# A change to a kernel

A Trainium2 kernel in raw Bass. Each change is traced through the code before it is run; then its result is given, and at the end why.

## The inputs

The reference program's inputs, by name, type and shape:

~~~text
x: float32 [625, 1024]
src: int32 [20625]
dst: int32 [20625]
edge_type_8: int32 [20625]
L0_gnn_weight: float32 [8, 1024, 1024]
L0_gnn_root: float32 [1024, 1024]
L0_gnn_bias: float32 [1024]
L0_gnn_w_gate: float32 [2048, 1024]
L0_gnn_b_gate: float32 [1024]
L0_ffn_weight_int8: int8 [1024, 1024]
L0_ffn_weight_scale: float32 [1024, 1]
L0_ffn_bias: float32 [1024]
L1_gnn_W: float32 [1024, 1024]
L1_gnn_b: float32 [1024]
L1_ffn_router_w: float32 [1024, 8]
L1_ffn_w1: float32 [8, 1024, 256]
L1_ffn_b1: float32 [8, 256]
L1_ffn_w2: float32 [8, 256, 1024]
L1_ffn_b2: float32 [8, 1024]
L1_ffn_sw1: float32 [1024, 256]
L1_ffn_sb1: float32 [256]
L1_ffn_sw2: float32 [256, 1024]
L1_ffn_sb2: float32 [1024]
~~~

## The kernel

This version passes the check below. Parts that the changes do not touch are left out, as marked.

~~~python
from contextlib import ExitStack
import numpy as np
import concourse.bass as bass
from concourse import mybir
F32 = mybir.dt.float32
F32R = mybir.dt.float32r
BF16 = mybir.dt.bfloat16
I32 = mybir.dt.int32
I8 = mybir.dt.int8
ALU = mybir.AluOpType
ACT = mybir.ActivationFunctionType
AX = mybir.AxisListType.X
N, D, R, E = 625, 1024, 8, 20625
P, C = 125, 5
NPAD = 626
HV = ((0, 314), (314, 312))
RI = R * N
TILES = 162
TG = 9
DUMMY = N * RI
ACCN = 128 * 24416
NACC = 2
CAP = 196
EPS = 1e-5
MAGIC = 12582912.0
RT = 10
SW = 2048
NHE = 3
NB = 8
KPACE = 4
ZPER = 4
class Queue:
    def __init__(self, sem):
        self.sem, self.n, self.items = sem, 0, []
    def __call__(self, fn, *waits, inc=True):
        self.items.append((waits, fn, (self.sem, 1) if inc else None))
        if inc:
            self.n += 1
        return (self.sem, self.n)
    def dma(self, sem, fn, *waits):
        self.items.append((waits, fn, (sem[0], 16)))
        sem[1] += 16
        return (sem[0], sem[1])
    def wait(self, *waits):
        self.items.append((waits, None, None))
    def emit(self, eng):
        seen = {}
# ... lines 48 to 56 left out
def gnn_ffn_kernel(nc, x, src, dst, typ, w_root, w_rel, w_gate, w_gnn, w_e1, w_e2, w_s1, w_s2, w_int8,
                   rbias, gbias, wscale, fbias, nbias, router, b1, b2, out):
    hd = nc.dram_tensor("h_scratch", (R, 2, P, C * 512), F32, kind="Internal").ap()
    xnd = nc.dram_tensor("xn_scratch", (P, C * D), F32, kind="Internal").ap()
    zxd = nc.dram_tensor("zx_scratch", (2, P, C * 512), F32, kind="Internal").ap()
    keyd = nc.dram_tensor("key_scratch", (TILES, 128), F32, kind="Internal").ap()
    accd = [nc.dram_tensor(f"adj_scratch{i}", (ACCN, 1), F32, kind="Internal").ap() for i in range(NACC)]
    x_v = x.rearrange("(c p) d -> p c d", p=P)
    out_v = out.rearrange("(c p) d -> p c d", p=P)
    with ExitStack() as ctx:
        def sb(name, shape, dt, where=ctx):
            return where.enter_context(nc.sbuf_tensor(name, shape, dt))
        def sem(name):
            return ctx.enter_context(nc.semaphore(name))
        def dsem(name):
            return [sem(name), 0]
        PE, DV, AC, PO, SP = (Queue(sem(f"done_{n}")) for n in ("pe", "dve", "act", "pool", "sp"))
        xTh = sb("xTh", [128, 8, NPAD], F32R)
        xTl = sb("xTl", [128, 8, NPAD], F32R)
        U = sb("U", [P, C, D], F32)
        stage = sb("stage", [128, 2, SW], F32)
        rh = sb("rh", [128, RT, 512], F32R)
        rl = sb("rl", [128, RT, 512], F32R)
        AT = sb("AT", [P, C, N], F32R)
        BA = sb("BA", [P, D], F32)
        BB = sb("BB", [P, D], F32)
        ident = sb("ident", [128, 128], F32)
        identb = sb("identb", [128, 128], BF16)
        onesf = sb("onesf", [128, 128], F32)
        ones2 = sb("ones2", [P, 2], F32R)
        st = sb("st", [P, C, 2, 6], F32)
        mv = sb("mv", [P, C, 2], F32)
        sm = sb("sm", [P, 8, C], F32)
        rc = sb("rc", [P, R, C], F32)
        epst = sb("epst", [P, 1], F32)
        deg = sb("deg", [P, 4, C], F32)
        zsc = sb("zsc", [P, 1], F32)
        qs = sb("qs", [P, 8], F32)
        triu = sb("triu", [128, 128], F32)
        wt8 = sb("wt8", [P, 8], F32)
        W8a = sb("W8a", [128, 4, D // 4], I32)
        ps = ctx.enter_context(nc.psum_tensor("ps", [128, NB, 512], F32))
        ph1 = ExitStack()
        He = sb("He", [P, NHE, 512], F32, ph1)
        crow = sb("crow", [1, N], F32, ph1)
# ... lines 102 to 104 left out
        Ar = sb("Ar", [P, 2, C, N], F32R, ph1)
        ph1.close()
        ph0 = ExitStack()
        sb("hole0", [P, NHE, 512], F32, ph0)
# ... lines 109 to 112 left out
        KR = sb("KR", [128, 2, TG * 128], F32, ph0)
        EQ = sb("EQ", [128, TG, 128], BF16, ph0)
# ... lines 115 to 121 left out
        Z = sb("Z", [128, 1526], F32, ph0)
        ph0.close()
        ph3 = ExitStack()
        uTh = sb("uTh", [128, 8, NPAD], F32R, ph3)
        uTl = sb("uTl", [128, 8, NPAD], F32R, ph3)
        sb("hole3", [P, 2 * C * D - 16 * NPAD], F32, ph3)
        X = sb("X", [P, C, D], F32, ph3)
        xch = sb("xch", [P, D], F32, ph3)
        ph3.close()
        ph4 = ExitStack()
        Wb = sb("Wb", [128, 8, D], BF16, ph4)
        xq = sb("xq", [P, C, D], BF16, ph4)
        xqT = sb("xqT", [128, 8, N], BF16, ph4)
        ph4.close()
        ph4 = ExitStack()
        sb("hole4", [128, 3 * C * D], F32, ph4)
        W8b = sb("W8b", [128, 4, D // 4], I32, ph4)
        ph4.close()
        ph5 = ExitStack()
        gh = sb("gh", [P, C, D], F32R, ph5)
        gl = sb("gl", [P, C, D], F32R, ph5)
        ph5.close()
        ph6 = ExitStack()
        hm = sb("hm", [128, 2, 2, NPAD], F32, ph6)
# ... lines 146 to 155 left out
        MK = sb("MK", [P, 2, C, 8], F32, ph6)
# ... lines 157 to 165 left out
        def bank():
            while turn[0] % NB in held:
                turn[0] += 1
            b = turn[0] % NB
            turn[0] += 1
            held.add(b)
            return b, readers[b]
        def free(b, *tokens):
            held.discard(b)
            readers[b] = tokens
        groups, tile_group = [], []
        s_ld = [dsem("s_ld0"), dsem("s_ld1")]
        loaded, nload = [], [0]
        used, nsplit, ntile, done_tiles = {}, [0], [0], [0]
        hi_done, lo_done = [], []
        def add_group(src_ap, n, rows, waits):
            for t in range(n):
                tile_group.append((len(groups), t))
            groups.append((src_ap, n, rows, waits))
        def load_group():
            g = nload[0]
            if g >= len(groups):
                return
            src_ap, n, rows, waits = groups[g]
            before = ()
            if g >= 2:
                last = max(i for i, (gg, _) in enumerate(tile_group) if gg == g - 2)
                before = (hi_done[last], lo_done[last])
            loaded.append(SP.dma(s_ld[g % 2], lambda e, g=g: e.dma_start(stage[0:rows, g % 2, 0:n * 512], src_ap),
                                 *before, *waits()))
            nload[0] += 1
            if g >= 3:
                zero_some(ZPER)
        def split_tile():
            i = nsplit[0]
            if i >= len(tile_group):
                return
            g, t = tile_group[i]
            rows, n = groups[g][2], groups[g][1]
            s = stage[0:rows, g % 2, t * 512:(t + 1) * 512]
            h, l = rh[0:rows, i % RT, :], rl[0:rows, i % RT, :]
            free_slot = (used[i - RT],) if i >= RT else ()
            a = AC(lambda e: e.copy(h, s), loaded[g], *free_slot)
            b = DV(lambda e: e.tensor_tensor(l, s, h.bitcast(F32), ALU.subtract), a)
            hi_done.append(a)
            lo_done.append(b)
            nsplit[0] += 1
            if t == n - 1:
                load_group()
        def split_ahead():
            while done_tiles[0] in used:
                done_tiles[0] += 1
            while nsplit[0] < min(done_tiles[0] + RT, len(tile_group)):
                split_tile()
        def next_tile():
            split_ahead()
            i = ntile[0]
            ntile[0] += 1
            return i, rh[:, i % RT, :], rl[:, i % RT, :], lo_done[i]
        no = lambda: ()
        h_stored = {}
        for q in range(4):
            add_group(w_root[q], 4, 128, no)
        for q in range(4 * R):
            add_group(w_rel[q], 4, 128, no)
        for hf in range(2):
# ... lines 232 to 237 left out
        for hf in range(2):
# ... lines 239 to 246 left out
        for n in range(9):
            if n < 8:
                add_group(w1_of(order[n + 1]), 4, 128, no)
            add_group(w2_of(order[n]), 4, 128, no)
        t_ones = PO(lambda e: e.memset(onesf[:], 1.0))
        t_z = PO(lambda e: e.memset(Z[:], 0.0))
        t_id = PO(lambda e: e.affine_select(out=ident[:], in_=onesf[:], pattern=[[-1, 128]], compare_op=ALU.is_equal,
                                            fill=0.0, base=0, channel_multiplier=1), t_ones)
        t_tri = PO(lambda e: e.affine_select(out=tri[:], in_=onesf[:], pattern=[[-1, 128]], compare_op=ALU.is_gt,
                                             fill=0.0, base=0, channel_multiplier=1), t_ones)
        t_dum = PO(lambda e: e.iota(dum[:], pattern=[[0, 1]], base=DUMMY, channel_multiplier=1,
                                    allow_small_or_imprecise_dtypes=True))
        t_triu = PO(lambda e: e.affine_select(out=triu[:], in_=onesf[:], pattern=[[1, 128]], compare_op=ALU.is_gt,
                                              fill=0.0, base=0, channel_multiplier=-1), t_ones)
        t_wt8 = PO(lambda e: e.iota(wt8[:], pattern=[[-1, 8]], base=8, channel_multiplier=0,
                                    allow_small_or_imprecise_dtypes=True))
        t_eps = DV(lambda e: e.memset(epst[:], EPS))
        t_o2 = DV(lambda e: e.tensor_copy(ones2[:], onesf[0:P, 0:2]), t_ones)
        t_idb = DV(lambda e: e.tensor_copy(identb[:], ident[:]), t_id)
        t_zsc = DV(lambda e: e.memset(zsc[:], 0.0))
        t_pad = [AC(lambda e, t=t: e.activation(t[:, :, N:NPAD], onesf[:, 0:8].unsqueeze(2), ACT.Copy, scale=0.0), t_ones)
                 for t in (xTh, xTl)]
        s_x = [dsem(f"s_x{c}") for c in range(C)]
        t_x = [SP.dma(s_x[c], lambda e, c=c: e.dma_start(U[:, c, :], x_v[:, c, :])) for c in range(C)]
        s_e = dsem("s_e")
        t_erz = [DV(lambda e, i=i: e.memset(er[i][:], 0)) for i in range(3)]
        s_key = dsem("s_key")
        for i, a in enumerate((src, dst, typ)):
            AC.dma(s_e, lambda e, i=i, a=a: e.dma_start(er[i][:, 0, :], a[0:10368].rearrange("(p q) -> p q", q=128)),
                   t_erz[i])
            AC.dma(s_e, lambda e, i=i, a=a: e.dma_start(er[i][0:80, 1, :], a[10368:20608].rearrange("(p q) -> p q", q=128)))
            t_e = AC.dma(s_e, lambda e, i=i, a=a: e.dma_start(er[i][80:81, 1, 0:17], a[20608:20625].rearrange("(p q) -> p q", q=17)))
        s_b = [dsem("s_ba"), dsem("s_bb")]
# ... lines 280 to 282 left out
        load_group()
        s_z = dsem("s_z")
        zeros = [(accd[i].rearrange("(p a b) o -> p a (b o)", p=128, a=16), a) for i in range(NACC) for a in range(16)]
        t_zero = (s_z[0], 16 * len(zeros))
        def zero_some(n):
            for v, a in zeros[:n]:
                SP.dma(s_z, lambda e, v=v, a=a: e.dma_start(v[:, a, :], Z[:]), t_z)
            del zeros[:n]
        class Norm:
            def __init__(self, source, dst, th, tl, after=()):
                self.source, self.dst, self.th, self.tl, self.after = source, dst, th, tl, after
                self.t_stat, self.t_norm, self.t_turn, self.t_pe = {}, {}, {}, {}
            def stats(self, c, hf, *ready):
                src = self.source[:, c, hf * 512:(hf + 1) * 512]
                self.t_stat[c, hf] = DV(lambda e: e.bn_stats(st[:, c, hf, :], src), *ready)
            def norm(self, c, *ready):
                t = DV(lambda e: e.bn_aggr(mv[:, c, :], st[:, c, :, :].rearrange("p a b -> p (a b)")),
                       self.t_stat[c, 0], self.t_stat[c, 1])
                var = mv[:, c, 1:2]
                s, y, a = (sm[:, i, c:c + 1] for i in range(3))
                t = AC(lambda e: e.activation(s, var, ACT.Sqrt, bias=epst[:, 0:1]), t, t_eps)
                t = DV(lambda e: e.reciprocal(y, s), t)
                t = DV(lambda e: e.scalar_tensor_tensor(out=a, in0=var, scalar=EPS, in1=y, op0=ALU.add, op1=ALU.mult), t)
                t = DV(lambda e: e.scalar_tensor_tensor(out=a, in0=a, scalar=-0.5, in1=y, op0=ALU.mult, op1=ALU.mult), t)
                t = DV(lambda e: e.scalar_tensor_tensor(out=sm[:, 3, c:c + 1], in0=a, scalar=1.5, in1=y, op0=ALU.add, op1=ALU.mult), t)
                self.t_norm[c] = DV(lambda e: e.tensor_scalar(self.dst[:, c, :], self.source[:, c, :], mv[:, c, 0:1],
                                                              sm[:, 3, c:c + 1], ALU.subtract, ALU.mult), t, *ready)
            def turn(self, c, *ready):
                self.t_turn[c], self.t_pe[c] = turn_chunk(self.dst, self.th, self.tl, c,
                                                          ready or (self.t_norm[c],), self.after)
        def turn_chunk(source, th, tl, c, ready, after=()):
            for q in range(2):
                b, w = bank()
                def go(e, q=q, b=b):
                    for j in range(4):
                        k = 4 * q + j
                        ins = e.transpose(ps[:, b, j * P:(j + 1) * P], source[:, c, k * 128:(k + 1) * 128], ident[0:P, 0:P])
                    return ins
                t = PE(go, *ready, *w, t_id)
                pv = ps[:, b, 0:4 * P].rearrange("p (k n) -> p k n", k=4)
                h = th[:, 4 * q:4 * q + 4, c * P:(c + 1) * P]
                l = tl[:, 4 * q:4 * q + 4, c * P:(c + 1) * P]
                a = AC(lambda e, h=h, pv=pv: e.copy(h, pv), t, *after)
                d = DV(lambda e, h=h, l=l, pv=pv: e.tensor_tensor(l, pv, h.bitcast(F32), ALU.subtract), a)
                free(b, a, d)
            return d, t
        def inv_sqrt(a, t):
            t = AC(lambda e: e.activation(a[:, 1, :], a[:, 0, :], ACT.Sqrt), t)
            t = DV(lambda e: e.reciprocal(a[:, 2, :], a[:, 1, :]), t)
            t = DV(lambda e: e.tensor_tensor(a[:, 1, :], a[:, 2, :], a[:, 2, :], ALU.mult), t)
            t = DV(lambda e: e.tensor_tensor(a[:, 1, :], a[:, 1, :], a[:, 0, :], ALU.mult), t)
            t = DV(lambda e: e.tensor_scalar(a[:, 1, :], a[:, 1, :], -0.5, 1.5, ALU.mult, ALU.add), t)
            return DV(lambda e: e.tensor_tensor(a[:, 3, :], a[:, 2, :], a[:, 1, :], ALU.mult), t)
        def accumulate(banks, K, first, last, stat, after=(), each=None, pace=None):
            done = {}
            tiles = {}
            def product(k, c, inc):
                if k not in tiles:
                    tiles[k] = next_tile()
                i, mh, ml, ready = tiles[k]
                b, w = banks[c]
                sh, sl, rows = stat(k, c)
                parts = [(sh, mh), (sh, ml)] + ([(sl, mh)] if sl is not None else [])
                def go(e):
                    for n, (a, m) in enumerate(parts):
                        ins = e.matmul(ps[0:P, b, :], a, m[0:rows, :], start=(first and k == 0 and n == 0),
                                       stop=(last and k == K - 1 and n == len(parts) - 1))
                    return ins
                pre = after(c) if callable(after) else after
                return PE(go, ready, *pre, *(w if first and k == 0 else ()), inc=inc)
            if each is None:
                for k in range(K):
                    for c in range(C):
                        done[c] = product(k, c, inc=(c == C - 1 or k == K - 1))
                    used[tiles[k][0]] = done[C - 1]
                    if pace:
                        pace(k)
            else:
                for c in range(C):
                    for k in range(K):
                        t = product(k, c, inc=(c == C - 1 or k == K - 1))
                        if c == C - 1:
                            used[tiles[k][0]] = t
                    done[c] = t
                    each(c, t)
            return [done[c] for c in range(C)]
        def x_stat(k, c):
            return xTh[:, k, c * P:(c + 1) * P], xTl[:, k, c * P:(c + 1) * P], 128
        s_xn = dsem("s_xn")
        n1 = Norm(U, U, xTh, xTl, tuple(t_pad))
        def n1_norm(c):
            for hf in range(2):
                n1.stats(c, hf, t_x[c])
            n1.norm(c)
        for c in range(3):
            n1_norm(c)
        n1.turn(0)
        n1.turn(1)
        def edge_keys():
            t_k0 = DV(lambda e: e.scalar_tensor_tensor(out=kr0[:], in0=er[0][:], scalar=float(RI), in1=er[1][:],
                                                       op0=ALU.mult, op1=ALU.add), t_e)
            t_k1 = DV(lambda e: e.scalar_tensor_tensor(out=kr1[:], in0=er[2][:], scalar=float(N), in1=kr0[:],
                                                       op0=ALU.mult, op1=ALU.add), t_k0)
            t_key = PO(lambda e: e.affine_select(out=kr1[:, 1, :], in_=kr1[:, 1, :], pattern=[[-1, 128]],
                                                 compare_op=ALU.is_ge, fill=float(DUMMY + 128), base=E - 10368 - 1,
                                                 channel_multiplier=-128), t_k1)
            t_keyd = PO.dma(s_key, lambda e: e.dma_start(keyd.rearrange("(g p) q -> p g q", g=2), kr1[:]), t_key, t_k1)
            b, w = bank()
            for g in range(2):
                t = PE(lambda e, g=g, b=b: e.transpose(ps[:, b, g * 81:(g + 1) * 81], kr1[:, g, :], ident[0:81, 0:81]),
                       t_key, t_id, *w)
            t_kc = DV(lambda e, b=b: e.tensor_copy(kc[:], ps[:, b, 0:TILES]), t)
            free(b, t_kc)
            return t_keyd, t_kc
# ... lines 397 to 401 left out
        def key_load(g):
            w = (kr_free[g - 2],) if g >= 2 else ()
            kr_loaded[g] = AC.dma(s_kr[g % 2], lambda e: e.dma_start(
                KR[:, g % 2, :], keyflat[g * TG * 128:(g + 1) * TG * 128].partition_broadcast(128)), keys[0], *w)
        acc_last = [None] * NACC
        def key_group(g):
# ... lines 408 to 420 left out
            for n in range(g * TG, (g + 1) * TG):
                k = n % NACC
                w = (acc_last[k],) if acc_last[k] else ()
                acc_last[k] = PO.dma(s_acc[k], lambda e, n=n, k=k: e.indirect_dma_start(
                    accd[k], bass.IndirectOffsetOnAxis(ap=idx[:, n:n + 1], axis=0), cnt[:, n:n + 1], None,
                    compute_op=ALU.add), t, t1, t_zero, *w)
        NG = TILES // TG
        keys = []
        def root_chunk(c, t):
            if c + 3 < C:
                n1_norm(c + 3)
            if c + 2 < C:
                n1.turn(c + 2)
            if c == 2:
                keys.extend(edge_keys())
                key_load(0)
                key_load(1)
        s_he = [dsem(f"s_he{i}") for i in range(NHE)]
        he = [0]
        he_free = [()] * NHE
        kg = [0]
        def key_pace(k):
            g = kg[0]
            if k % KPACE == 0 and g < NG:
                key_group(g)
                if g + 2 < NG:
                    key_load(g + 2)
                kg[0] += 1
        u_done = {}
# ... lines 450 to 484 left out
        def load_adj(r):
            t = (a_done[r - 1],) if r else ()
            for k in range(NACC):
                t = (PO.dma(s_ac, lambda e, k=k: e.dma_start(
                    acb[:].rearrange("p (c i) -> p c i", c=C),
                    accd[k][0:N * RI, :].rearrange("(c p f) o -> p c (f o)", c=C, p=P)[:, :, r * N:(r + 1) * N],
                    accum_op=ALU.add if k else ALU.bypass), acc_last[0], acc_last[1], *t),)
            acc_loaded[r] = t
        def sum_adj(r):
            w = (a_used[r - 2], tot_done[r - 2]) if r >= 2 else ()
            arv = Ar[:, r % 2, :, :].rearrange("p c i -> p (c i)")
            a_done[r] = DV(lambda e: e.tensor_copy(arv, acb[:]), *acc_loaded[r], *w)
            flat = Atot[:].rearrange("p c i -> p (c i)")
            arf = arv.bitcast(F32)
            if r == 0:
                tot_done[r] = PO(lambda e: e.tensor_copy(flat, arf), a_done[r])
            else:
                tot_done[r] = PO(lambda e: e.tensor_tensor(flat, flat, arf, ALU.add), a_done[r], tot_done[r - 1])
        def a_stat(r):
            return lambda k, c: (Ar[:, r % 2, k, c * P:(c + 1) * P], None, P)
        u_turn, u_pe = {}, {}
        def n_turn(c):
            u_turn[c], u_pe[c] = turn_chunk(U, uTh, uTl, c, (u_done[c, 0], u_done[c, 1]), u_over)
# ... lines 508 to 515 left out
        def turn_adjacency():
            t = tot_done[R - 1]
            for c in range(C):
                t = PO(lambda e, c=c: e.tensor_tensor(Atot[:, c, c * P:(c + 1) * P], Atot[:, c, c * P:(c + 1) * P],
                                                      ident[0:P, 0:P], ALU.add), t)
            t_self = t
            out = []
            for ic in range(C):
                (b, w), (b_, w_) = bank(), bank()
                def turn_adj(e, ic=ic, b=b, b_=b_):
                    for jc in range(C):
                        o = ps[0:P, b, jc * P:(jc + 1) * P] if jc < 4 else ps[0:P, b_, 0:P]
                        ins = e.transpose(o, Atot[:, jc, ic * P:(ic + 1) * P], ident[0:P, 0:P])
                    return ins
                t = PE(turn_adj, t_self, *w, *w_)
                t1 = AC(lambda e, ic=ic, b=b: e.copy(AT[:, ic, 0:4 * P], ps[0:P, b, 0:4 * P]), t)
                t2 = AC(lambda e, ic=ic, b=b_: e.copy(AT[:, ic, 4 * P:N], ps[0:P, b, 0:P]), t)
                free(b, t1)
                free(b_, t2)
                out += [t1, t2]
            d = DV(lambda e: e.tensor_reduce(deg[:, 0, :], Atot[:], AX, ALU.add), t_self)
            return out, inv_sqrt(deg, d), d
        load_adj(0)
        sum_adj(0)
        load_adj(1)
        u_over = ()
        for r in range(R):
            (b, w), (b_, w_) = bank(), bank()
            def counts(e, b=b, b_=b_, r=r):
                for o, (n0, nn) in ((b, (0, 314)), (b_, (313, 312))):
                    for j in range(C):
                        ins = e.matmul(ps[0:1, o, 0:nn], ones2[:, 0:1], Ar[:, r % 2, j, n0:n0 + nn], start=(j == 0), stop=(j == C - 1))
                return ins
            t = PE(counts, a_done[r], t_o2, *w, *w_)
            pre = (crow_read,) if r else ()
            t1 = DV(lambda e, b=b: e.tensor_scalar(crow[:, 0:314], ps[0:1, b, 0:314], 1.0, None, ALU.max), t, *pre)
            t2 = DV(lambda e, b=b_: e.tensor_scalar(crow[:, 314:N], ps[0:1, b, 1:312], 1.0, None, ALU.max), t)
# ... lines 553 to 555 left out
            def columns(e, b=rc_bank[0]):
                for c in range(C):
                    ins = e.matmul(ps[0:P, b, c:c + 1], crow[:, c * P:(c + 1) * P], onesf[0:1, 0:1], start=True, stop=True)
                return ins
            for hf in range(2):
# ... lines 561 to 567 left out
                elif r < R - 1:
                    done = accumulate(banks, C, True, True, a_stat(r), after=(a_done[r],))
                else:
                    done = accumulate(banks, C, True, True, a_stat(r), after=(a_done[r],), each=lambda c, t: u_chunk(c, t, banks))
                    a_used[r] = done[-1]
                    split_ahead()
                    break
                for c in range(C):
                    b = banks[c][0]
                    cols = slice(hf * 512, (hf + 1) * 512)
                    t = DV(lambda e, b=b, c=c, cols=cols, r=r: e.scalar_tensor_tensor(
                        out=U[:, c, cols], in0=ps[0:P, b, :], scalar=rc[:, r, c:c + 1], in1=U[:, c, cols],
                        op0=ALU.mult, op1=ALU.add), done[c], t_rc, u_done[c, hf])
                    u_done[c, hf] = t
                    free(b, t)
                if hf == 0 and r == R - 1:
                    t_AT, t_dinv, t_deg = turn_adjacency()
                    u_over = (*t_AT, t_deg, crow_read, a_used[R - 2], *[f for s in range(NHE) for f in he_free[s]])
                if hf == 1:
                    a_used[r] = done[-1]
                if hf == 0 and r + 1 < R:
                    sum_adj(r + 1)
                    if r + 2 < R:
                        load_adj(r + 2)
        x_free = (a_used[R - 1],)
        s_xr = dsem("s_xr")
        t_xr = SP.dma(s_xr, lambda e: e.dma_start(X[:].rearrange("p c d -> p (c d)"), xnd), t_xnd, *x_free)
        s_xc, s_zc = dsem("s_xc"), dsem("s_zc")
        t_prep, t_gap = {}, {}
        def prepare():
            lx = lz = x_free + (u_done[0, 0],)
            for c in range(C):
                a = AC(lambda e, c=c: e.activation(U[:, c, :], U[:, c, :], ACT.Tanh), u_pe[c])
                t_gap[c] = DV(lambda e, c=c: e.tensor_tensor(U[:, c, :], U[:, c, :], X[:, c, :], ALU.subtract), a, t_xr)
                l = SP.dma(s_xc, lambda e, c=c: e.dma_start(xch[:], x_v[:, c, :]), *lx)
                p = PO(lambda e, c=c: e.tensor_tensor(X[:, c, :], X[:, c, :], xch[:], ALU.add), l, t_gap[c])
                lx = (p,)
                for hf in range(2):
                    l = SP.dma(s_zc, lambda e, c=c, hf=hf: e.dma_start(
                        BA[:, hf * 512:(hf + 1) * 512], zxd[hf].rearrange("p (c n) -> p c n", c=C)[:, c, :]),
                        *lz, *h_stored[R, hf])
                p2 = PO(lambda e, c=c: e.tensor_tensor(BA[:], U[:, c, :], BA[:], ALU.mult), l, t_gap[c])
                t_prep[c] = PO(lambda e, c=c: e.tensor_tensor(X[:, c, :], X[:, c, :], BA[:], ALU.add), p, p2)
                lz = (t_prep[c],)
        def u_stat(k, c):
            return uTh[:, k, c * P:(c + 1) * P], uTl[:, k, c * P:(c + 1) * P], 128
        x1 = {}
        def z_out(hf, c, b, t):
            cols = slice(hf * 512, (hf + 1) * 512)
            t = DV(lambda e: e.tensor_tensor(U[:, c, cols], ps[0:P, b, :], U[:, c, cols], ALU.mult), t, t_prep[c])
            free(b, t)
            x1[c, hf] = DV(lambda e: e.tensor_tensor(X[:, c, cols], X[:, c, cols], U[:, c, cols], ALU.add), t, t_prep[c])
        n2 = Norm(X, U, None, None)
        banks = [bank() for _ in range(C)]
        def z0(c, t):
            if c == 0:
                n_turn(C - 1)
            if c == 2:
                prepare()
        done = accumulate(banks, 8, True, True, u_stat, after=lambda c: (u_turn[c],), each=z0)
        split_ahead()
        for c in range(C):
            z_out(0, c, banks[c][0], done[c])
        for c in range(C):
            n2.stats(c, 0, x1[c, 0])
        s_w8 = dsem("s_w8")
        SP.dma(s_w8, lambda e: e.dma_start(W8a[:].rearrange("p k n -> p (k n)"), w_int8[:, 0:1024]))
        t_w8 = SP.dma(s_w8, lambda e: e.dma_start(W8b[:].rearrange("p k n -> p (k n)"), w_int8[:, 1024:2048]), *t_prep.values())
        t_ws = SP.dma(s_b[0], lambda e: e.dma_start(BA[:], wscale.partition_broadcast(P)), *t_prep.values())
        t_fb = SP.dma(s_b[1], lambda e: e.dma_start(BB[:], fbias.partition_broadcast(P)), *t_prep.values())
        banks2 = [bank() for _ in range(C)]
        t_max, t_xf = {}, {}
        def z1(c, t):
            z_out(1, c, banks2[c][0], t)
            n2.stats(c, 1, x1[c, 1])
            n2.norm(c)
            t_max[c] = DV(lambda e: e.tensor_reduce(sm[:, 4, c:c + 1], U[:, c, :], AX, ALU.max, apply_absolute_value=True), n2.t_norm[c])
            t_xf[c] = PO(lambda e: e.tensor_tensor(X[:, c, :], X[:, c, :], BB[:], ALU.add), n2.t_norm[c], t_fb)
        done = accumulate(banks2, 8, True, True, u_stat, each=z1)
        z_end = done[-1]
        w8 = lambda k: (W8a if k < 4 else W8b)[:, k % 4, :].bitcast(I8)
        t = DV(lambda e: e.tensor_reduce(qs[:, 0:1], sm[:, 4, :], AX, ALU.max), *t_max.values())
        b, w = bank()
        t = PE(lambda e, b=b: e.transpose(ps[0:1, b, 0:P], qs[:, 0:1], ident[0:P, 0:P]), t, *w)
        t = DV(lambda e, b=b: e.tensor_reduce(qs[0:1, 1:2], ps[0:1, b, 0:P], AX, ALU.max), t)
        free(b, t)
        b, w = bank()
        t = PE(lambda e, b=b: e.matmul(ps[0:P, b, 0:1], onesf[0:1, 0:P], qs[0:1, 1:2], start=True, stop=True), t, *w)
        t_xs = DV(lambda e, b=b: e.tensor_scalar(qs[:, 2:3], ps[0:P, b, 0:1], 1.0 / 127.0, EPS, ALU.mult, ALU.max), t)
        free(b, t_xs)
        t = DV(lambda e: e.reciprocal(qs[:, 3:4], qs[:, 2:3]), t_xs)
        t_wb = [PO(lambda e, k=k: e.tensor_copy(Wb[:, k, :], w8(k)), t_w8, z_end) for k in (0, 1, 4, 5)]
        t_wb += [AC(lambda e, k=k: e.copy(Wb[:, k, :], w8(k)), t_w8, z_end) for k in (2, 3, 6, 7)]
        t_q = {}
        t_qT = {}
        def quantise(c):
            d = DV(lambda e: e.tensor_scalar(U[:, c, :], U[:, c, :], qs[:, 3:4], MAGIC, ALU.mult, ALU.add), t)
            t_q[c] = DV(lambda e: e.tensor_scalar(xq[:, c, :], U[:, c, :], -MAGIC, 127.0, ALU.add, ALU.min), d, z_end)
            b, w = bank()
            pb = ps[:, b, :].bitcast(BF16)
            def turn_q(e):
                for k in range(8):
                    ins = e.transpose(pb[:, k * 128:k * 128 + P], xq[:, c, k * 128:(k + 1) * 128], identb[0:P, 0:P])
                return ins
            m = PE(turn_q, t_q[c], t_idb, *w)
            src = pb.rearrange("p (k n) -> p k n", k=8)[:, :, 0:P]
            t_qT[c] = DV(lambda e: e.tensor_scalar(xqT[:, :, c * P:(c + 1) * P], src, -128.0, None, ALU.max), m)
            free(b, t_qT[c])
        n3 = Norm(X, U, xTh, xTl, (z_end,))
        x2 = {}
        for c in range(C):
            quantise(c)
        for c in range(C):
            t = []
            for hf in range(2):
                cols = slice(hf * 512, (hf + 1) * 512)
                b, w = bank()
                def ffn(e, c=c, b=b, cols=cols):
                    for k in range(8):
                        ins = e.matmul(ps[0:P, b, :], xqT[:, k, c * P:(c + 1) * P], Wb[:, k, cols], start=(k == 0), stop=(k == 7))
                    return ins
                ffn_end = PE(ffn, t_qT[c], *t_wb, *w)
                d = DV(lambda e, c=c, b=b, cols=cols: e.scalar_tensor_tensor(
                    out=U[:, c, cols], in0=ps[0:P, b, :], scalar=qs[:, 2:3], in1=BA[:, cols], op0=ALU.mult, op1=ALU.mult),
                    ffn_end, t_ws, t_q[c])
                free(b, d)
                t.append(d)
            for hf in range(2):
                cols = slice(hf * 512, (hf + 1) * 512)
                x2[c, hf] = DV(lambda e, c=c, cols=cols: e.tensor_tensor(X[:, c, cols], X[:, c, cols], U[:, c, cols], ALU.add),
                               t[hf], t_xf[c])
                n3.stats(c, hf, x2[c, hf])
            n3.norm(c)
            if c:
                n3.turn(c - 1)
        t_nb = SP.dma(s_b[0], lambda e: e.dma_start(BA[:], nbias.partition_broadcast(P)), d)
        g_done = {}
        def g_out(hf, c, b, t):
            cols = slice(hf * 512, (hf + 1) * 512)
            t = DV(lambda e: e.tensor_tensor(U[:, c, cols], ps[0:P, b, :], BA[:, cols], ALU.add), t, t_nb, n3.t_pe[c])
            free(b, t)
            a = AC(lambda e: e.activation(gh[:, c, cols], U[:, c, cols], ACT.Copy, scale=deg[:, 3, c:c + 1]),
                   t, t_dinv, ffn_end)
            g_done[c, hf] = DV(lambda e: e.scalar_tensor_tensor(
                out=gl[:, c, cols], in0=U[:, c, cols], scalar=deg[:, 3, c:c + 1], in1=gh[:, c, cols].bitcast(F32),
                op0=ALU.mult, op1=ALU.subtract), a, ffn_end)
        banks = [bank() for _ in range(C)]
        def g0(c, t):
            if c == 0:
                n3.turn(C - 1)
        done = accumulate(banks, 8, True, True, x_stat, after=lambda c: (n3.t_turn[c],), each=g0)
        split_ahead()
        for c in range(C):
            g_out(0, c, banks[c][0], done[c])
        banks3 = [bank() for _ in range(C)]
        accumulate(banks3, 8, True, True, x_stat, each=lambda c, t: g_out(1, c, banks3[c][0], t))
        split_ahead()
        s_sm = dsem("s_sm")
        n4 = Norm(X, U, xTh, xTl)
        x3 = {}
        for c in range(C):
            for hf in range(2):
                cols = slice(hf * 512, (hf + 1) * 512)
                b, w = bank()
                def spread(e, c=c, b=b, cols=cols, k0=0, k1=C):
                    for k in range(k0, k1):
                        for m in (gh, gl):
                            ins = e.matmul(ps[0:P, b, :], AT[:, k, c * P:(c + 1) * P], m[:, k, cols],
                                           start=(k == 0 and m is gh), stop=(k == C - 1 and m is gl))
                    return ins
                for k in range(C):
                    gnn_end = PE(lambda e, k=k, f=spread: f(e, k0=k, k1=k + 1), g_done[k, hf], *t_AT, *w, inc=(k == C - 1))
                x3[c, hf] = DV(lambda e, c=c, b=b, cols=cols: e.scalar_tensor_tensor(
                    out=X[:, c, cols], in0=ps[0:P, b, :], scalar=deg[:, 3, c:c + 1], in1=X[:, c, cols],
                    op0=ALU.mult, op1=ALU.add), gnn_end, t_dinv)
                free(b, x3[c, hf])
                n4.stats(c, hf, x3[c, hf])
            n4.norm(c, *[g_done[c, hf] for hf in range(2)])
            if c:
                n4.turn(c - 1)
        n4.turn(C - 1)
        t_xT = tuple(n4.t_turn.values())
        t_n = n4.t_norm
        SP.dma(s_sm, lambda e: e.dma_start(rw[:].rearrange("p k n -> p (k n)"), router), gnn_end)
        SP.dma(s_sm, lambda e: e.dma_start(b1s[:].rearrange("p k n -> p (k n)"), b1))
        t_sm = SP.dma(s_sm, lambda e: e.dma_start(b2s[:], b2))
        a = AC(lambda e: e.copy(rwh[:], rw[:]), t_sm)
        t_rw = DV(lambda e: e.tensor_tensor(rwl[:], rw[:], rwh[:].bitcast(F32), ALU.subtract), a)
        def router_logits():
            t_l = []
            for v0, vn in HV:
                b, w = bank()
                def route(e, b=b, v0=v0, vn=vn):
                    for k in range(8):
                        for n, (s, m) in enumerate(((rwh, xTh), (rwl, xTh), (rwh, xTl))):
                            ins = e.matmul(ps[0:8, b, 0:vn], s[:, k, :], m[:, k, v0:v0 + vn], start=(k == 0 and n == 0),
                                           stop=(k == 7 and n == 2))
                    return ins
# ... lines 766 to 770 left out
            def turn_logits(e):
                for c in range(C):
                    ins = e.transpose(ps[0:P, b, 8 * c:8 * c + 8], lgT[:, c * P:(c + 1) * P], ident[0:8, 0:8])
                return ins
# ... lines 775 to 839 left out
        t_g = DV(lambda e: e.tensor_tensor(ga[3][:], ga[2][:], col(2), ALU.mult), t)
        def first_max(values, mask, t):
            t = DV(lambda e: e.tensor_reduce(gs[:, 3, :], values, AX, ALU.max), t)
            t = DV(lambda e: e.tensor_tensor(ga[4][:], values, col(3), ALU.is_equal), t)
            t = DV(lambda e: e.tensor_tensor(ga[4][:], ga[4][:], wtb, ALU.mult), t, t_wt8)
            t = DV(lambda e: e.tensor_reduce(gs[:, 4, :], ga[4][:], AX, ALU.max), t)
            return DV(lambda e: e.tensor_tensor(mask, ga[4][:], col(4), ALU.is_equal), t)
# ... lines 847 to 852 left out
        def ranks(e, b=b):
            m = MK[:].rearrange("p a c n -> p (a c n)")
            e.matmul(ps[0:P, b, 0:80], triu[0:P, 0:P], m, start=True, stop=True)
            return e.matmul(ps[0:P, b, 80:160], onesf[0:P, 0:P], m, start=True, stop=True)
# ... lines 857 to 887 left out
        def turn_comb(e, b=b, b_=b_):
            for c in range(C):
                o = ps[0:9, b, c * P:(c + 1) * P] if c < 4 else ps[0:9, b_, 0:P]
                ins = e.transpose(o, comb[:, c, :], ident[0:P, 0:P])
            return ins
# ... lines 893 to 897 left out
        for hf in range(2):
# ... lines 899 to 911 left out
        for hf in range(2):
            for c in range(C):
                t = SP.dma(s_out, lambda e, c=c, hf=hf: e.dma_start(out_v[:, c, hf * 512:(hf + 1) * 512],
                                                                   X[:, c, hf * 512:(hf + 1) * 512]), y_done[c, hf])
        SP.wait(t)
        block = ctx.enter_context(nc.Block())
        @block.sync
        def _(eng):
            SP.emit(eng)
        @block.gpsimd
        def _(eng):
            PO.emit(eng)
        @block.scalar
        def _(eng):
            AC.emit(eng)
        @block.vector
        def _(eng):
            DV.emit(eng)
        @block.tensor
        def _(eng):
            PE.emit(eng)
def u_rb_done(u_done):
    return u_done[0, 0]
def _program(nc, arrays):
    args = {n: nc.dram_tensor(f"in_{n}", a.shape, mybir.dt.from_np(a.dtype), kind="ExternalInput").ap()
            for n, a in arrays.items()}
    out = nc.dram_tensor("out_0", (N, D), F32, kind="ExternalOutput").ap()
    gnn_ffn_kernel(nc, *args.values(), out)
def _layout(i):
    i = {k: np.asarray(v) for k, v in i.items()}
    def square(w):
        k = w.shape[0] // 512
        return w.reshape(k, 4, 128, 2, 512).transpose(3, 0, 2, 1, 4).reshape(2 * k, 128, 2048)
    def up(w):
        return w.reshape(-1, 8, 128, 256).transpose(0, 2, 1, 3).reshape(-1, 128, 2048)
    def down(w):
        return w.reshape(-1, 2, 128, 2, 512).transpose(0, 2, 3, 1, 4).reshape(-1, 128, 2048)
# ... lines 949 to 967 left out
def kernel(**inputs):
    import concourse.bacc as _bacc
    from concourse.bass_utils import run_bass_kernel_spmd as _run
    arrays = _layout(inputs)
    nc = _bacc.Bacc("TRN2", target_bir_lowering=False, num_devices=1)
    _program(nc, arrays)
    r = _run(nc, [{f"in_{n}": a for n, a in arrays.items()}], core_ids=[0])
    return r.results[0]["out_0"]
~~~

## The check

Each version is built for the chip and then run in the instruction-level simulator with its race detector on. The run must end, and the outputs must be finite and agree with the reference within bounds. A version can fail by a data race, a semaphore race, a deadlock, NaN or inf, wrong values, a read of memory that it has not written, or a refusal by the build. The simulator fills memory that was never written with NaN and refuses most reads of bytes that still belong to an earlier tile.

## Change 1, to the kernel above

~~~diff
--- before.py
+++ after.py
@@ -71,8 +71,13 @@
         def dsem(name):
             return [sem(name), 0]
         PE, DV, AC, PO, SP = (Queue(sem(f"done_{n}")) for n in ("pe", "dve", "act", "pool", "sp"))
+        phx = ExitStack()
+        ZX = sb("ZX", [P, C, D], F32, phx)
+        XS = sb("XS", [P, C, D], F32, phx)
+        phx.close()
         xTh = sb("xTh", [128, 8, NPAD], F32R)
         xTl = sb("xTl", [128, 8, NPAD], F32R)
+        sb("holex", [128, 2 * C * D - 16 * NPAD], F32)
         U = sb("U", [P, C, D], F32)
         stage = sb("stage", [128, 2, SW], F32)
         rh = sb("rh", [128, RT, 512], F32R)
@@ -89,6 +94,7 @@
         sm = sb("sm", [P, 8, C], F32)
         rc = sb("rc", [P, R, C], F32)
         epst = sb("epst", [P, 1], F32)
+        magt = sb("magt", [P, 1], F32)
         deg = sb("deg", [P, 4, C], F32)
         zsc = sb("zsc", [P, 1], F32)
         qs = sb("qs", [P, 8], F32)
@@ -126,7 +132,6 @@
         uTl = sb("uTl", [128, 8, NPAD], F32R, ph3)
         sb("hole3", [P, 2 * C * D - 16 * NPAD], F32, ph3)
         X = sb("X", [P, C, D], F32, ph3)
-        xch = sb("xch", [P, D], F32, ph3)
         ph3.close()
         ph4 = ExitStack()
         Wb = sb("Wb", [128, 8, D], BF16, ph4)
@@ -212,10 +217,10 @@
             nsplit[0] += 1
             if t == n - 1:
                 load_group()
-        def split_ahead():
+        def split_ahead(most=RT):
             while done_tiles[0] in used:
                 done_tiles[0] += 1
-            while nsplit[0] < min(done_tiles[0] + RT, len(tile_group)):
+            for _ in range(min(most, done_tiles[0] + RT - nsplit[0], len(tile_group) - nsplit[0])):
                 split_tile()
         def next_tile():
             split_ahead()
@@ -260,7 +265,8 @@
                                               fill=0.0, base=0, channel_multiplier=-1), t_ones)
         t_wt8 = PO(lambda e: e.iota(wt8[:], pattern=[[-1, 8]], base=8, channel_multiplier=0,
                                     allow_small_or_imprecise_dtypes=True))
-        t_eps = DV(lambda e: e.memset(epst[:], EPS))
+        DV(lambda e: e.memset(epst[:], EPS))
+        t_eps = DV(lambda e: e.memset(magt[:], MAGIC))
         t_o2 = DV(lambda e: e.tensor_copy(ones2[:], onesf[0:P, 0:2]), t_ones)
         t_idb = DV(lambda e: e.tensor_copy(identb[:], ident[:]), t_id)
         t_zsc = DV(lambda e: e.memset(zsc[:], 0.0))
@@ -295,18 +301,25 @@
             def stats(self, c, hf, *ready):
                 src = self.source[:, c, hf * 512:(hf + 1) * 512]
                 self.t_stat[c, hf] = DV(lambda e: e.bn_stats(st[:, c, hf, :], src), *ready)
-            def norm(self, c, *ready):
+            def begin(self, c):
                 t = DV(lambda e: e.bn_aggr(mv[:, c, :], st[:, c, :, :].rearrange("p a b -> p (a b)")),
                        self.t_stat[c, 0], self.t_stat[c, 1])
+                self.t_root = AC(lambda e: e.activation(sm[:, 0, c:c + 1], mv[:, c, 1:2], ACT.Sqrt, bias=epst[:, 0:1]), t, t_eps)
+            def finish(self, c, *ready, act=False):
                 var = mv[:, c, 1:2]
                 s, y, a = (sm[:, i, c:c + 1] for i in range(3))
-                t = AC(lambda e: e.activation(s, var, ACT.Sqrt, bias=epst[:, 0:1]), t, t_eps)
-                t = DV(lambda e: e.reciprocal(y, s), t)
+                t = DV(lambda e: e.reciprocal(y, s), self.t_root)
                 t = DV(lambda e: e.scalar_tensor_tensor(out=a, in0=var, scalar=EPS, in1=y, op0=ALU.add, op1=ALU.mult), t)
                 t = DV(lambda e: e.scalar_tensor_tensor(out=a, in0=a, scalar=-0.5, in1=y, op0=ALU.mult, op1=ALU.mult), t)
                 t = DV(lambda e: e.scalar_tensor_tensor(out=sm[:, 3, c:c + 1], in0=a, scalar=1.5, in1=y, op0=ALU.add, op1=ALU.mult), t)
-                self.t_norm[c] = DV(lambda e: e.tensor_scalar(self.dst[:, c, :], self.source[:, c, :], mv[:, c, 0:1],
-                                                              sm[:, 3, c:c + 1], ALU.subtract, ALU.mult), t, *ready)
+                if act:
+                    t = DV(lambda e: e.scalar_tensor_tensor(out=a, in0=mv[:, c, 0:1], scalar=-1.0, in1=sm[:, 3, c:c + 1],
+                                                            op0=ALU.mult, op1=ALU.mult), t)
+                    self.t_norm[c] = AC(lambda e: e.activation(self.dst[:, c, :], self.source[:, c, :], ACT.Identity, bias=a,
+                                                               scale=sm[:, 3, c:c + 1]), t, *ready)
+                else:
+                    self.t_norm[c] = DV(lambda e: e.tensor_scalar(self.dst[:, c, :], self.source[:, c, :], mv[:, c, 0:1],
+                                                                  sm[:, 3, c:c + 1], ALU.subtract, ALU.mult), t, *ready)
             def turn(self, c, *ready):
                 self.t_turn[c], self.t_pe[c] = turn_chunk(self.dst, self.th, self.tl, c,
                                                           ready or (self.t_norm[c],), self.after)
@@ -373,10 +386,14 @@
         def n1_norm(c):
             for hf in range(2):
                 n1.stats(c, hf, t_x[c])
-            n1.norm(c)
-        for c in range(3):
-            n1_norm(c)
+            n1.begin(c)
+        n1_norm(0)
+        n1_norm(1)
+        n1.finish(0)
+        n1_norm(2)
+        n1.finish(1)
         n1.turn(0)
+        n1.finish(2)
         n1.turn(1)
         def edge_keys():
             t_k0 = DV(lambda e: e.scalar_tensor_tensor(out=kr0[:], in0=er[0][:], scalar=float(RI), in1=er[1][:],
@@ -431,6 +448,8 @@
                 n1_norm(c + 3)
             if c + 2 < C:
                 n1.turn(c + 2)
+            if c + 3 < C:
+                n1.finish(c + 3)
             if c == 2:
                 keys.extend(edge_keys())
                 key_load(0)
@@ -535,6 +554,20 @@
                 out += [t1, t2]
             d = DV(lambda e: e.tensor_reduce(deg[:, 0, :], Atot[:], AX, ALU.add), t_self)
             return out, inv_sqrt(deg, d), d
+        s_zc, s_xc, s_xl = dsem("s_zc"), dsem("s_xc"), dsem("s_xl")
+        t_parts = []
+        def gate_parts(r):
+            if r == 1:
+                for hf in range(2):
+                    t_zx = SP.dma(s_zc, lambda e, hf=hf: e.dma_start(
+                        ZX[:, :, hf * 512:(hf + 1) * 512], zxd[hf].rearrange("p (c n) -> p c n", c=C)), p1_end, *h_stored[R, hf])
+                t_parts.append(t_zx)
+            if r == 2:
+                t = SP.dma(s_xc, lambda e: e.dma_start(XS[:], x_v), p1_end)
+                for c in range(C):
+                    t = PO.dma(s_xl, lambda e, c=c: e.dma_start(XS[:, c, :], xnd[:, c * D:(c + 1) * D], accum_op=ALU.add), t, t_xnd)
+                t_parts.append(t)
+        p1_end = done[-1]
         load_adj(0)
         sum_adj(0)
         load_adj(1)
@@ -580,6 +613,8 @@
                         op0=ALU.mult, op1=ALU.add), done[c], t_rc, u_done[c, hf])
                     u_done[c, hf] = t
                     free(b, t)
+                if hf == 0:
+                    gate_parts(r)
                 if hf == 0 and r == R - 1:
                     t_AT, t_dinv, t_deg = turn_adjacency()
                     u_over = (*t_AT, t_deg, crow_read, a_used[R - 2], *[f for s in range(NHE) for f in he_free[s]])
@@ -592,31 +627,27 @@
         x_free = (a_used[R - 1],)
         s_xr = dsem("s_xr")
         t_xr = SP.dma(s_xr, lambda e: e.dma_start(X[:].rearrange("p c d -> p (c d)"), xnd), t_xnd, *x_free)
-        s_xc, s_zc = dsem("s_xc"), dsem("s_zc")
         t_prep, t_gap = {}, {}
         def prepare():
-            lx = lz = x_free + (u_done[0, 0],)
             for c in range(C):
                 a = AC(lambda e, c=c: e.activation(U[:, c, :], U[:, c, :], ACT.Tanh), u_pe[c])
                 t_gap[c] = DV(lambda e, c=c: e.tensor_tensor(U[:, c, :], U[:, c, :], X[:, c, :], ALU.subtract), a, t_xr)
-                l = SP.dma(s_xc, lambda e, c=c: e.dma_start(xch[:], x_v[:, c, :]), *lx)
-                p = PO(lambda e, c=c: e.tensor_tensor(X[:, c, :], X[:, c, :], xch[:], ALU.add), l, t_gap[c])
-                lx = (p,)
-                for hf in range(2):
-                    l = SP.dma(s_zc, lambda e, c=c, hf=hf: e.dma_start(
-                        BA[:, hf * 512:(hf + 1) * 512], zxd[hf].rearrange("p (c n) -> p c n", c=C)[:, c, :]),
-                        *lz, *h_stored[R, hf])
-                p2 = PO(lambda e, c=c: e.tensor_tensor(BA[:], U[:, c, :], BA[:], ALU.mult), l, t_gap[c])
-                t_prep[c] = PO(lambda e, c=c: e.tensor_tensor(X[:, c, :], X[:, c, :], BA[:], ALU.add), p, p2)
-                lz = (t_prep[c],)
+                o = slice(512, D)
+                p = PO(lambda e, c=c: e.tensor_tensor(ZX[:, c, o], ZX[:, c, o], U[:, c, o], ALU.mult), t_gap[c], *t_parts)
+                t_prep[c] = PO(lambda e, c=c: e.tensor_tensor(XS[:, c, o], XS[:, c, o], ZX[:, c, o], ALU.add), p)
         def u_stat(k, c):
             return uTh[:, k, c * P:(c + 1) * P], uTl[:, k, c * P:(c + 1) * P], 128
         x1 = {}
         def z_out(hf, c, b, t):
             cols = slice(hf * 512, (hf + 1) * 512)
-            t = DV(lambda e: e.tensor_tensor(U[:, c, cols], ps[0:P, b, :], U[:, c, cols], ALU.mult), t, t_prep[c])
-            free(b, t)
-            x1[c, hf] = DV(lambda e: e.tensor_tensor(X[:, c, cols], X[:, c, cols], U[:, c, cols], ALU.add), t, t_prep[c])
+            if hf == 0:
+                t = DV(lambda e: e.tensor_tensor(ZX[:, c, cols], ps[0:P, b, :], ZX[:, c, cols], ALU.add), t, *t_parts)
+                free(b, t)
+                t = DV(lambda e: e.tensor_tensor(U[:, c, cols], ZX[:, c, cols], U[:, c, cols], ALU.mult), t, t_gap[c])
+            else:
+                t = DV(lambda e: e.tensor_tensor(U[:, c, cols], ps[0:P, b, :], U[:, c, cols], ALU.mult), t, t_prep[c])
+                free(b, t)
+            x1[c, hf] = DV(lambda e: e.tensor_tensor(X[:, c, cols], XS[:, c, cols], U[:, c, cols], ALU.add), t, t_prep[c])
         n2 = Norm(X, U, None, None)
         banks = [bank() for _ in range(C)]
         def z0(c, t):
@@ -632,18 +663,23 @@
             n2.stats(c, 0, x1[c, 0])
         s_w8 = dsem("s_w8")
         SP.dma(s_w8, lambda e: e.dma_start(W8a[:].rearrange("p k n -> p (k n)"), w_int8[:, 0:1024]))
-        t_w8 = SP.dma(s_w8, lambda e: e.dma_start(W8b[:].rearrange("p k n -> p (k n)"), w_int8[:, 1024:2048]), *t_prep.values())
-        t_ws = SP.dma(s_b[0], lambda e: e.dma_start(BA[:], wscale.partition_broadcast(P)), *t_prep.values())
-        t_fb = SP.dma(s_b[1], lambda e: e.dma_start(BB[:], fbias.partition_broadcast(P)), *t_prep.values())
+        t_w8 = SP.dma(s_w8, lambda e: e.dma_start(W8b[:].rearrange("p k n -> p (k n)"), w_int8[:, 1024:2048]), *x_free)
+        t_ws = SP.dma(s_b[0], lambda e: e.dma_start(BA[:], wscale.partition_broadcast(P)), u_done[0, 0])
+        t_fb = SP.dma(s_b[1], lambda e: e.dma_start(BB[:], fbias.partition_broadcast(P)), u_done[0, 0])
         banks2 = [bank() for _ in range(C)]
         t_max, t_xf = {}, {}
         def z1(c, t):
             z_out(1, c, banks2[c][0], t)
             n2.stats(c, 1, x1[c, 1])
-            n2.norm(c)
+            n2.begin(c)
+            if c:
+                absmax(c - 1)
+            n2.finish(c, act=c < C - 1)
+        def absmax(c):
             t_max[c] = DV(lambda e: e.tensor_reduce(sm[:, 4, c:c + 1], U[:, c, :], AX, ALU.max, apply_absolute_value=True), n2.t_norm[c])
             t_xf[c] = PO(lambda e: e.tensor_tensor(X[:, c, :], X[:, c, :], BB[:], ALU.add), n2.t_norm[c], t_fb)
         done = accumulate(banks2, 8, True, True, u_stat, each=z1)
+        absmax(C - 1)
         z_end = done[-1]
         w8 = lambda k: (W8a if k < 4 else W8b)[:, k % 4, :].bitcast(I8)
         t = DV(lambda e: e.tensor_reduce(qs[:, 0:1], sm[:, 4, :], AX, ALU.max), *t_max.values())
@@ -656,13 +692,14 @@
         t_xs = DV(lambda e, b=b: e.tensor_scalar(qs[:, 2:3], ps[0:P, b, 0:1], 1.0 / 127.0, EPS, ALU.mult, ALU.max), t)
         free(b, t_xs)
         t = DV(lambda e: e.reciprocal(qs[:, 3:4], qs[:, 2:3]), t_xs)
-        t_wb = [PO(lambda e, k=k: e.tensor_copy(Wb[:, k, :], w8(k)), t_w8, z_end) for k in (0, 1, 4, 5)]
-        t_wb += [AC(lambda e, k=k: e.copy(Wb[:, k, :], w8(k)), t_w8, z_end) for k in (2, 3, 6, 7)]
+        t_wb = [PO(lambda e, k=k: e.tensor_copy(Wb[:, k, :], w8(k)), t_w8, z_end) for k in (0, 1)]
+        t_wb += [AC(lambda e, k=k: e.copy(Wb[:, k, :], w8(k)), t_w8, z_end) for k in range(2, 8)]
         t_q = {}
         t_qT = {}
+        for c in range(C):
+            t_q[c] = AC(lambda e, c=c: e.activation(U[:, c, :], U[:, c, :], ACT.Identity, bias=magt[:, 0:1], scale=qs[:, 3:4]), t, t_max[c])
         def quantise(c):
-            d = DV(lambda e: e.tensor_scalar(U[:, c, :], U[:, c, :], qs[:, 3:4], MAGIC, ALU.mult, ALU.add), t)
-            t_q[c] = DV(lambda e: e.tensor_scalar(xq[:, c, :], U[:, c, :], -MAGIC, 127.0, ALU.add, ALU.min), d, z_end)
+            t_q[c] = DV(lambda e: e.tensor_scalar(xq[:, c, :], U[:, c, :], -MAGIC, 127.0, ALU.add, ALU.min), t_q[c], z_end)
             b, w = bank()
             pb = ps[:, b, :].bitcast(BF16)
             def turn_q(e):
@@ -673,11 +710,17 @@
             src = pb.rearrange("p (k n) -> p k n", k=8)[:, :, 0:P]
             t_qT[c] = DV(lambda e: e.tensor_scalar(xqT[:, :, c * P:(c + 1) * P], src, -128.0, None, ALU.max), m)
             free(b, t_qT[c])
-        n3 = Norm(X, U, xTh, xTl, (z_end,))
+        t_pad = [AC(lambda e, t=t: e.activation(t[:, :, N:NPAD], onesf[:, 0:8].unsqueeze(2), ACT.Copy, scale=0.0), x1[C - 1, 1])
+                 for t in (xTh, xTl)]
+        n3 = Norm(X, U, xTh, xTl, (x1[C - 1, 1], *t_pad))
         x2 = {}
+        quantise(0)
+        quantise(1)
         for c in range(C):
-            quantise(c)
-        for c in range(C):
+            if c + 2 < C:
+                quantise(c + 2)
+            if c:
+                split_ahead(2)
             t = []
             for hf in range(2):
                 cols = slice(hf * 512, (hf + 1) * 512)
@@ -697,9 +740,10 @@
                 x2[c, hf] = DV(lambda e, c=c, cols=cols: e.tensor_tensor(X[:, c, cols], X[:, c, cols], U[:, c, cols], ALU.add),
                                t[hf], t_xf[c])
                 n3.stats(c, hf, x2[c, hf])
-            n3.norm(c)
+            n3.begin(c)
             if c:
                 n3.turn(c - 1)
+            n3.finish(c, act=c < C - 1)
         t_nb = SP.dma(s_b[0], lambda e: e.dma_start(BA[:], nbias.partition_broadcast(P)), d)
         g_done = {}
         def g_out(hf, c, b, t):
@@ -721,7 +765,6 @@
             g_out(0, c, banks[c][0], done[c])
         banks3 = [bank() for _ in range(C)]
         accumulate(banks3, 8, True, True, x_stat, each=lambda c, t: g_out(1, c, banks3[c][0], t))
-        split_ahead()
         s_sm = dsem("s_sm")
         n4 = Norm(X, U, xTh, xTl)
         x3 = {}
@@ -742,9 +785,12 @@
                     op0=ALU.mult, op1=ALU.add), gnn_end, t_dinv)
                 free(b, x3[c, hf])
                 n4.stats(c, hf, x3[c, hf])
-            n4.norm(c, *[g_done[c, hf] for hf in range(2)])
+            n4.begin(c)
             if c:
                 n4.turn(c - 1)
+            if c > 1:
+                split_ahead(3)
+            n4.finish(c, *[g_done[c, hf] for hf in range(2)], act=c < C - 1)
         n4.turn(C - 1)
         t_xT = tuple(n4.t_turn.values())
         t_n = n4.t_norm
~~~

### Trace

1. Hunks.
- `ZX`, `XS` [125,5,1024] F32 in a scope closed at once; `xTh`, `xTl`, `holex` take the same bytes.
- `magt` added, `xch` removed, `split_ahead(most)`.
- `t_eps` is now the `magt` memset.
- `norm` split into `begin` and `finish`, with an ACT variant; n1 calls interleaved; `root_chunk` calls `finish`.
- `gate_parts`: DMAs into `ZX` (`s_zc`) and `XS` (`s_xc`, `s_xl`); `p1_end`.
- `prepare` and `z_out` use `ZX`, `XS`.
- New waits for `W8b`, `BA`, `BB` loads; `absmax` delayed.
- `Wb` copies moved, scaling on ACT, second `t_pad`, `quantise` interleaved.
- n3, n4 use `begin`/`finish`; `split_ahead` calls moved.

2. Is `self.t_root`, a single attribute, the right token? Trace order: `n1_norm(0)` sets it to the chunk 0 Sqrt, and `n1_norm(1)` overwrites it with the chunk 1 Sqrt. `finish(0)` therefore waits on chunk 1's Sqrt. After `n1_norm(2)`, `finish(1)` waits on chunk 2's Sqrt, and so does `finish(2)`. Each wait is for a count of `done_act` at or above the needed one, and every AC increment is attached to an engine instruction, so the count covers the earlier Sqrt. No cycle forms: chunk 1's `bn_aggr` precedes `finish(0)` on DV. In `root_chunk` and for n2, n3 and n4, `begin(c)` and `finish(c)` pair with no other `begin` between.

3. `t_eps`: the unnamed `epst` memset still increments `done_dve` (count 1), and `magt` gives count 2. Waiting for 2 needs both. `magt` is read by the `t_q` activation, which waits on a far later DV count.

4. The alias in bytes per partition. `ZX` is 0 to 20480 and `XS` is 20480 to 40960. `xTh` is 8×626×4 = 20032, `xTl` runs 20032 to 40064, and `holex` is (10240−10016)×4 = 896, for a total of 40960. `U` starts clear of `XS`. Growth is about 900 bytes, so no space sum is made.

5. Who last touches `xTh`/`xTl` before the `gate_parts` DMAs? They are read by `x_stat` matmuls of phase 1, and all three SP loads wait on `p1_end = done[-1]`. The lines that set `done` there (450 to 484) are left out. If it is the last accumulate, matmuls finish in program order and it covers them. The writers in `turn_chunk` were waited on by those matmuls. The first `t_pad` was waited on by the turn copies through `after`. `h_stored[R, hf]` orders the `zxd` reads.

6. Semaphores of `gate_parts`. `s_zc`: two DMAs, token 32, disjoint columns, and only 32 is waited on. `s_xc`: one DMA, 16. `s_xl`: chunk 0 waits `s_xc`≥16 and `t_xnd`. Chunk c waits `s_xl`≥16c, with one in flight at a time, and the last token is 80. The accumulate is issued from GpSimd, as the Trainium skill's "DMA: Bandwidth & Descriptors" requires. `xnd[:, c*D:(c+1)*D]` is [125,1024], matching `XS[:, c, :]`.

7. Values. Old: X = xn + x + gap·zx + ps·gap on both halves. New, hf 1: `XS` = x + xn + zx·gap, then `X = XS + ps·gap`. New, hf 0: `U = (ps+zx)·gap`, `X = XS + U`. The sums agree. In the ACT norm, bias = −mean·rstd and scale = rstd gives the same value. The ACT scaling is a single-rounded fma with `MAGIC`, which still rounds to an integer.

8. Order inside the gate. Pool's `p` reads `U[:, c, 512:]` after `t_gap[c]`, and the hf 1 write of it waits `t_prep[c]`, which waits `p`. The hf 0 DV work touches columns 0:512 only. `X[:, c, cols]` is overwritten after `t_prep[c]`, which follows `t_gap[c]`, its reader. `prepare()` runs at c == 2 of `z0`, so the tokens exist before `z_out`.

9. `W8b` lies at 61440 to 65536 of the phase region. In ph3, `uTh`, `uTl` and `hole3` end at 40960 and `X` at 61440, so `W8b` covered the removed `xch`. Its remaining conflict is ph1's `Ar`. It waits `x_free`, and it sits on SP behind `t_xr`, which holds the same wait. `a_used[7]` follows the turn matmuls gated by `u_over`, which includes `t_AT` and so Pool's last `Ar` read through `tot_done[7]`. `BA` and `BB` wait on the last `u_done[0,0]`, a DV count in the r = 7 trip. Their earlier readers are in left-out lines.

10. `absmax(c-1)` waits `t_norm[c-1]`. It is queued on DV before `finish(c)`, and the ACT norm it needs depends only on earlier DV work. The ACT norm writes `U[:, c, :]`, whose readers `x1[c,0]` and `x1[c,1]` precede it through stats, `bn_aggr` and the `finish` chain. `t_xf` writes `X` after `t_norm`. `sm[:, 2, c]` as bias is written by the `t` that the activation waits on.

11. Second `t_pad`. It writes column 625 of each k of `xTh` (bytes 2500+2504k, up to 20032) and of `xTl` (up to 40064), under those names, after `x1[4,1]`. The last DV reader of `XS` is `x1[4,1]`. The DV accesses to `ZX` have lower counts. Pool's accesses end at `t_prep[4]`, which `x1[4,1]` waits on. n3's turns carry the same wait, so `router_logits` reads a pad column rewritten after the alias.

12. The `t_q` lambdas. The closure `quantise` reads `t_q[c]` as a wait before it reassigns. The `ffn` evacuation waits `t_q[c]`, by then the DV token: `quantise(c)` ran at or before trip c−2, or up front for c = 0 and 1. AC order is six `Wb` copies, five scalings, the pads. The copies need `t_w8` and `z_end`, neither of which waits on later AC work. `xq` and `xqT` overlay `uTh`/`uTl` behind `z_end`.

13. n3 and n4 on ACT. n3's norm writes `U[:, c, :]` after `x2[c, *]` through the chain. `turn(c-1)` waits `t_norm[c-1]`, set in the previous trip. `g_out` waits `n3.t_pe[c]`, and the final DV norm of chunk 4 precedes `turn(4)` in `g0`. n4's finish passes `g_done` as waits. On AC, the Sqrt for c comes first, then the turn copies for c−1, then the Identity for c, and each needs only earlier entries. In the n3 and n4 loops at most one bank is held at a time, and each is freed at trace time.

14. `split_ahead`. The count min(most, done+10−nsplit, rest) equals the old bound when `most=RT`, and a negative count gives an empty range. `next_tile` still calls it in full, so `lo_done[i]` exists. The extra calls touch only slots already in `used`. A split waits on `loaded[g]`, and the SP entries ahead of it wait on earlier work. The `rw` load waits `gnn_end`, and is traced after the loop's splits.

15. Forecast. No printed line shows an unordered access, an unwritten read or a cycle. The riskiest new accesses are the DMAs into `ZX` and `XS` over `xTh`/`xTl`, closed by the wait on `p1_end`, and the way back, closed by `x1[C - 1, 1]` in the new `t_pad`. Doubt remains over the left-out readers of `BA` and `BB`, and over `done`. A pass is expected.

Verdict before the run: it passes the check (chance of passing: 66 in 100).

### Result

The version passed the check.

## Why change 1 passed

A near version read memory that it had not written, or went out of bounds:

~~~text
RuntimeError: Attempt to read data for sbuf tensor xTh (id: 8) accessed memory that's potentially conflicting with
  - ZX (line 68, 
~~~

From that version to this one:

~~~diff
--- before.py
+++ after.py
@@ -711,5 +711,7 @@
             t_qT[c] = DV(lambda e: e.tensor_scalar(xqT[:, :, c * P:(c + 1) * P], src, -128.0, None, ALU.max), m)
             free(b, t_qT[c])
-        n3 = Norm(X, U, xTh, xTl, (x1[C - 1, 1],))
+        t_pad = [AC(lambda e, t=t: e.activation(t[:, :, N:NPAD], onesf[:, 0:8].unsqueeze(2), ACT.Copy, scale=0.0), x1[C - 1, 1])
+                 for t in (xTh, xTl)]
+        n3 = Norm(X, U, xTh, xTl, (x1[C - 1, 1], *t_pad))
         x2 = {}
         quantise(0)
~~~

The weak spot is the alias: `ZX` and `XS` (bytes 0 to 40960 of each partition) are loaded over `xTh` and `xTl` in mid-kernel. The turns of n3 and n4 rewrite only `c * P:(c + 1) * P`, columns 0 to 624. `HV = ((0, 314), (314, 312))` makes `route` read `m[:, k, v0:v0 + vn]` up to column 625. Before the change the first `t_pad` wrote that column and nothing printed overlaid it later.

The deciding rule is the checker's, shown in the message: a read under the name `xTh` of bytes still belonging to `ZX` is refused. The near version lacked the second `t_pad`. `xTh`'s pad elements lie at bytes 2500 + 2504k, the last ending at 20032, all inside `ZX` (0 to 20480), which is the pair named. The reader is not named; it is likely a `route` matmul.

The second `t_pad` rewrites `t[:, :, N:NPAD]` after `x1[C - 1, 1]`, the last DV read of `XS`, which waits on `t_prep[4]` and so on Pool's last access. `*t_pad` in n3's `after` puts it ahead of the turn copies and the matmuls behind them. On the chip a stale pad would likely reach only pad columns, the logits' among them (not run; the experts' reads are in left-out lines).

The trace in hindsight. The forecast was right. Step 11 decided it, on the byte map of step 4; both recount. Step 9 is false in "the turn matmuls gated by `u_over`": `turn_chunk` passes `after` to the ACT copy, not to the PE transposes. The order still holds, since PE's `turn_adj` waits `t_self`, which follows `tot_done[R - 1]`, ahead of the matmuls behind `a_used[R - 1]`. Step 5 (`done`) and step 9 (`Ar` under `W8b`, readers of `BA` and `BB`) rested on left-out lines. The pass settles those doubts for the simulator only.

To carry over. When a change overlays a temporary tensor on a live one that is reused afterwards, list every column later read under the old name, pad columns included. Check that each is rewritten under that name after the temporary's last access.
